# A change to a kernel

A Trainium2 kernel in raw Bass. Each change is traced through the code before it is run; then its result is given, and at the end why.

## The inputs

From the reference program:

~~~python
kernel_name = 'mk_vit_tower_d1_tok_img1024_r4_e19257'
~~~

The reference program's inputs, by name, type and shape:

~~~text
x: float32 [32, 3, 64, 64]
L0_tok_W: float32 [256, 768]
L0_tok_b: float32 [256]
L0_tok_pos_emb: float32 [16, 256]
L0_attn_W_kqv: float32 [256, 768]
L0_attn_b_kqv: float32 [768]
L0_attn_W_proj: float32 [256, 256]
L0_attn_b_proj: float32 [256]
L0_attn_slopes: float32 [16]
L0_ffn_fast_b: float32 [16, 16]
L0_ffn_w_fc: float32 [1024, 256]
L0_ffn_w_proj: float32 [256, 1024]
L0_ffn_u: float32 [1024, 16]
L0_ffn_v: float32 [16, 256]
L0_ffn_gate: float32 []
~~~

## The kernel

This version passes the check below. Parts that the changes do not touch are left out, as marked.

~~~python
from contextlib import ExitStack
import numpy as np
import concourse.bass as bass
from concourse import mybir
F32 = mybir.dt.float32
F32R = mybir.dt.float32r
BF16 = mybir.dt.bfloat16
ALU = mybir.AluOpType
ACT = mybir.ActivationFunctionType
AX = mybir.AxisListType
P = 128
IMAGES, CH, IMG, PATCH = 32, 3, 64, 16
SIDE = IMG // PATCH
S = SIDE * SIDE
TOK = IMAGES * S
FEAT = CH * PATCH * PATCH
E = 256
H, D = 16, 16
HID, RANK = 1024, 16
KF, KE, KH = FEAT // P, E // P, HID // P
HALVES = 2
HT = TOK // HALVES
BH = HT // P
BLOCKS = TOK // P
IPB = P // S
HPG = P // D
GRP = H // HPG
PAIR = 32
PAIRS_H = HT // PAIR
PPB = P // PAIR
IMG_H = HT // S
QUAD = 4
NEG_INF = -1e30
EPS = 1e-5
SCORES = GRP * IMG_H
FOLD = 4 * 2 * RANK
C_ID = 0
C_DUO = C_ID + P
C_QUAD = C_DUO + 2
C_REL = C_QUAD + QUAD
C_NEG = C_REL + S
C_IMG = C_NEG + S
C_SLOPE = C_IMG + 2
C_GATE = C_SLOPE + H
C_QB = C_GATE + 1
C_KB = C_QB + GRP
C_VB = C_KB + GRP
C_END = C_VB + GRP
def build_program(nc, head, pos, tail, consts, w_q, w_k, w_v, w_fc, w_mlp, w_proj, proj_bias, u_t0, v_t0,
                  out_t):
    with ExitStack() as ctx:
        def sb(name, shape, dt=F32):
            return ctx.enter_context(nc.sbuf_tensor(name, shape, dt))
        def sem(name):
            return ctx.enter_context(nc.semaphore(name))
        psum = ctx.enter_context(nc.psum_tensor("psum", [P, 8, 512], F32))
        bank = [psum[:, i, :] for i in range(8)]
# ... lines 58 to 64 left out
        fc_sb = sb("fc_sb", [P, KH, E])
        mlp_sb = sb("mlp_sb", [P, KE, HID])
# ... lines 67 to 74 left out
        img_mask = const_sb[:, C_IMG:C_IMG + 2]
# ... lines 76 to 82 left out
        table_junk = sb("table_junk", [P, 1])
        eps_sb = sb("eps_sb", [P, 1])
# ... lines 85 to 92 left out
        fc_sum = sb("fc_sum", [P, KH])
        mlp_sum = sb("mlp_sum", [P, KE])
        fc_scale = sb("fc_scale", [P, 4, KH])
        mlp_scale = sb("mlp_scale", [P, 3, KE])
        fc_over = sb("fc_over", [P, KH, E], BF16)
        fc_under = sb("fc_under", [P, KH, E], BF16)
        mlp_over = sb("mlp_over", [P, KE, HID], BF16)
        mlp_under = sb("mlp_under", [P, KE, HID], BF16)
# ... lines 101 to 104 left out
        u_t = sb("u_t", [FOLD, HID], F32R)
# ... lines 106 to 120 left out
        prob = sb("prob", [P, HALVES, SCORES, S])
        prob_n = sb("prob_n", [P, SCORES, 2, S])
# ... lines 123 to 125 left out
        srec = sb("srec", [P, HALVES, SCORES])
# ... lines 127 to 130 left out
        RING, PART_RING = 4, 3
# ... lines 132 to 137 left out
        out_sb = tail_sb[:, :, :, :].rearrange("p b k t -> p (b k t)")[:, 0:HALVES * KE * HT].rearrange(
            "p (f m t) -> p f m t", f=HALVES, m=KE)
        tok_ps = [bank[b][:, 0:E] for b in range(BLOCKS)]
        zt_ps = [bank[4], bank[5]]
        q_ps = [bank[6], bank[3]]
        k_ps = [bank[7], bank[7]]
        v_ps = [bank[0], bank[6]]
        s_ps = [psum[:, 1:3, 0:HT], psum[:, 4:6, 0:HT]]
        vf_ps = bank[0][:, 0:KE * RANK]
        y_ps = [psum[:, 0:4, 0:HT], psum[:, 4:8, 0:HT]]
        o_ps = [bank[b][:, 0:E] for b in (0, 1, 4, 5)]
        fct_ps = [psum[:, i:i + 2, :] for i in (6, 2)]
        ut_ps = [bank[4], bank[5]]
        mlpt_ps = [psum[:, i:i + 2, :] for i in (2, 6)]
        z2t_ps = [bank[2], bank[3]]
        h2t_ps = [bank[3], bank[6]]
        low_ps = [bank[1][:, 0:HT], bank[4][:, 0:HT]]
        FCB = [bank[i] for i in (0, 2, 1, 0, 5, 1, 2, 0)]
        mlp_ps = [[bank[7][:, m * HT:(m + 1) * HT] for m in range(KE)],
                  [bank[3][:, 0:HT], bank[6][:, 0:HT]]]
        head_in = [sem(f"head_in{i}") for i in range(KF)]
        pos_in = sem("pos_in")
        tail_in = [sem(f"tail_in{i}") for i in range(BH)]
        const_in = sem("const_in")
        q_in, k_in, v_in = sem("q_in"), sem("k_in"), sem("v_in")
        fc_in = [sem(f"fc_in{i}") for i in range(2)]
        mlp_in = [sem(f"mlp_in{i}") for i in range(KE)]
        u_in, v0_in = sem("u_in"), sem("v0_in")
        proj_in = sem("proj_in")
        proj_bias_in = sem("proj_bias_in")
        out_done = sem("out_done")
        warm_set = sem("warm_set")
        eps_set = sem("eps_set")
        q_zero = sem("q_zero")
        posb_done = sem("posb_done")
        identr_done = sem("identr_done")
        identbf_done = sem("identbf_done")
        alibi_step = sem("alibi_step")
        q_w_hi, k_w_hi, v_w_hi = sem("q_w_hi"), sem("k_w_hi"), sem("v_w_hi")
        q_w_lo, k_w_lo, v_w_lo = sem("q_w_lo"), sem("k_w_lo"), sem("v_w_lo")
        fold_step = sem("fold_step")
        fc_summed, fc_summed_act = sem("fc_summed"), sem("fc_summed_act")
        fc_scaled = sem("fc_scaled")
        mlp_summed = sem("mlp_summed")
        mlp_scaled = sem("mlp_scaled")
        fc_over_act, fc_over_dve, fc_under_pool = sem("fc_over_act"), sem("fc_over_dve"), sem("fc_under_pool")
        mlp_over_pool, mlp_under_pool = sem("mlp_over_pool"), sem("mlp_under_pool")
        fct_turned = sem("fct_turned")
        fct_ready = sem("fct_ready")
        mlpt_turned = sem("mlpt_turned")
        mlpt_ready = sem("mlpt_ready")
        vf_done, vf_copied = sem("vf_done"), sem("vf_copied")
        u_step = sem("u_step")
        ut_turned = sem("ut_turned")
        ut_ready = sem("ut_ready")
        tok_done = sem("tok_done")
        h1_ready = sem("h1_ready")
        bn1 = sem("bn1")
        var1 = sem("var1")
# ... lines 197 to 205 left out
        v_done = sem("v_done")
        q_copied = sem("q_copied")
        k_copied = sem("k_copied")
# ... lines 209 to 211 left out
        v_copied = sem("v_copied")
        s_done = sem("s_done")
        max_ready = sem("max_ready")
        shift_ready = sem("shift_ready")
# ... lines 216 to 218 left out
        norm_ready = sem("norm_ready")
        pt_ready = sem("pt_ready")
        y_done = sem("y_done")
        duo_ready = sem("duo_ready")
# ... lines 223 to 226 left out
        var2 = sem("var2")
        std2 = sem("std2")
# ... lines 229 to 247 left out
        WARM_PRODUCTS = 14
        STEPS = KH // 2
        LAST = KF - 2
        Q, K, V = 0, 1, 2
        FC_DVE = 2
        @block.sync
        def _(sp):
# ... lines 255 to 265 left out
            for i in range(2):
                half = slice(i * KH // 2, (i + 1) * KH // 2)
                sp.dma_start(fc_sb[:, half, :], w_fc[:, half, :]).then_inc(fc_in[i], 16)
            sp.dma_start(proj_bias_sb[:, :], proj_bias.broadcast_to([P, E])).then_inc(proj_bias_in, 16)
            for o in range(KE):
                sp.dma_start(mlp_sb[:, o, :], w_mlp[:, o, :]).then_inc(mlp_in[o], 16)
            sp.dma_start(u_sb[:, :, :], u_t0).then_inc(u_in, 16)
            sp.dma_start(proj_sb[:, :, :], w_proj).then_inc(proj_in, 16)
# ... lines 274 to 280 left out
        def _(pe):
            def embed(k, b):
                lhs = head_sb[:, k, b * P:(b + 1) * P] if b < BH else tail_sb[:, b - BH, k, :]
                return pe.matmul(tok_ps[b], lhs, head_sb[:, k, HT:HT + E], start=k == 0, stop=k == KF - 1)
            def turn(f, src, dst, ready, signal):
                for b in range(BH):
                    pe.wait_ge(ready, f * BH + b + 1)
                    for k in range(KE):
                        mm = pe.transpose(dst[:, k * HT + b * P:k * HT + (b + 1) * P],
                                          src[:, f * BH + b, k * P:(k + 1) * P], ident)
                mm.then_inc(signal, 1)
# ... lines 292 to 304 left out
            def query(f):
                qkv(f, Q, q_ps, q_w_hi, q_w_lo, q_done)
            def key(f):
                qkv(f, K, k_ps, k_w_hi, k_w_lo, k_done)
            def value(f):
                pe.wait_ge(v_w_hi, 1)
                pe.wait_ge(v_w_lo, 1)
                pe.wait_ge(zt_hi_ready, f + 1)
                pe.wait_ge(zt_lo_ready, f + 1)
                for b in range(BH):
                    t = slice(b * P, (b + 1) * P)
                    for k in range(KE):
                        hi, lo = kqv_hi[:, V, k, :], kqv_lo[:, V, k, :]
                        for i, (part, w) in enumerate(((zt_hi, hi), (zt_hi, lo), (zt_lo, hi))):
                            mm = pe.matmul(v_ps[f][:, b * E:(b + 1) * E], part[f][:, k, t], w,
                                           start=k == 0 and i == 0, stop=k == KE - 1 and i == 2)
                mm.then_inc(v_done, 1)
            def score_bias(f):
                pe.wait_ge(alibi_step, 4)
                pe.wait_ge(identr_done, 1)
                for r in range(2):
                    for i, part in enumerate((alibi_hi, alibi_lo)):
                        bias = part[:, r * HPG:(r + 1) * HPG, :].rearrange("p (o h) s -> p o (h s)", o=1)
                        pe.matmul(s_ps[f][:, r, :], ident_r[:, :], bias.broadcast_to([P, BH, HPG * S]),
                                  start=i == 0, stop=False, skip_group_check=True)
            def scores(f):
                pe.wait_ge(q_copied, f + 1)
                pe.wait_ge(k_spread_act, f + 1)
                pe.wait_ge(k_spread_dve, f + 1)
                pe.wait_ge(k_spread_pool, f + 1)
                for b in range(BH):
                    for g in range(GRP):
                        c = (b * GRP + g) * QUAD * S
                        for j in range(PPB):
                            n = b * PPB + j
                            for i in range(2):
                                for r in range(2):
                                    rows = slice(r * 64, (r + 1) * 64)
                                    mm = pe.matmul(
                                        s_ps[f][j * PAIR:(j + 1) * PAIR, r, c:c + QUAD * S],
                                        q_pad[rows, f, g * PAIRS_H + n, 2 * i:2 * i + 2, :],
                                        k_spread[rows, f, g * IMG_H + 2 * n + i, :, :],
                                        start=False, stop=True, skip_group_check=True)
                mm.then_inc(s_done, 1)
            def values(f):
                pe.wait_ge(v_copied, f + 1)
                for b in range(BH):
                    pe.wait_ge(pt_ready, f * BH + b + 1)
                    for g in range(GRP):
                        for i in range(QUAD):
                            r, h = divmod(2 * i, QUAD)
                            c = (g * BH + b) * 2 * PAIR
                            e = g * P + i * PAIR
                            for j in range(PPB):
                                keys = slice(j * PAIR, (j + 1) * PAIR)
                                mm = pe.matmul(y_ps[f][i * PAIR:(i + 1) * PAIR, j, c:c + 2 * PAIR],
                                               v_sb2[keys, f, b, e:e + PAIR],
                                               prob_t[keys, f, r, b, g * QUAD + h:g * QUAD + h + 2, :],
                                               start=True, stop=True)
                mm.then_inc(y_done, 1)
            def project(f):
                pe.wait_ge(proj_in, 16)
                pe.wait_ge(yt_ready, f + 1)
                for b in range(BH):
                    for g in range(GRP):
                        mm = pe.matmul(o_ps[f * BH + b], yt[:, f, g, b * P:(b + 1) * P], proj_sb[:, g, :],
                                       start=g == 0, stop=g == GRP - 1)
                    mm.then_inc(o_done, 1)
            def fold_v():
                pe.wait_ge(v0_in, 16)
                for k in range(KE):
                    mm = pe.matmul(vf_ps[:, k * RANK:(k + 1) * RANK], v_sb[:, k * P:(k + 1) * P], v_sb[:, E:E + RANK],
                                   start=True, stop=True)
                mm.then_inc(vf_done, 1)
            def turn_u():
                pe.wait_ge(u_step, 6)
                for i in range(2):
                    for m in range(4):
                        mm = pe.transpose(ut_ps[i][:, m * P:(m + 1) * P],
                                          u_fold[:, 4 * i + m, :, :, :, :].bitcast(F32), ident)
                    mm.then_inc(ut_turned, 1)
            def turn_fc(i):
                pe.wait_ge(identbf_done, 1)
                pe.wait_ge(fc_under_pool, KH // 2 * (i + 1))
                pe.wait_ge(fc_over_dve, FC_DVE)
                pe.wait_ge(fc_over_act, KH // 2 * (i + 1) - FC_DVE)
                for k in range(KE):
                    for m in range(4):
                        for n, part in enumerate((fc_over, fc_under)):
                            mm = pe.matmul(fct_ps[i][:, k, m * P:(m + 1) * P], part[:, 4 * i + m, k * P:(k + 1) * P],
                                           ident_bf[:, :], start=n == 0, stop=n == 1)
                mm.then_inc(fct_turned, 1)
            def turn_mlp(i):
                pe.wait_ge(mlp_over_pool, KE)
                pe.wait_ge(mlp_under_pool, KE)
                for m in range(4):
                    h = slice((4 * i + m) * P, (4 * i + m + 1) * P)
                    for o in range(KE):
                        c = (m % 2 * KE + o) * P
                        for n, part in enumerate((mlp_over, mlp_under)):
                            mm = pe.matmul(mlpt_ps[i][:, m // 2, c:c + P], part[:, o, h], ident_bf[:, :],
                                           start=n == 0, stop=n == 1)
                mm.then_inc(mlpt_turned, 1)
            def low_rank(f):
                pe.wait_ge(fold_step, 3)
                pe.wait_ge(z2t_hi_ready, f + 1)
                pe.wait_ge(z2t_lo_ready, f + 1)
                for k in range(KE):
                    for i, part in enumerate((z2t_hi, z2t_lo)):
                        mm = pe.matmul(low_ps[f], v_fold[:, k, :, :, :], part[f][:, k, :],
                                       start=k == 0 and i == 0, stop=k == KE - 1 and i == 1)
                mm.then_inc(low_done, 1)
            def hidden_main(f, j):
                n = f * STEPS + j
                pe.wait_ge(fct_ready, j // 2 + 1)
                for a in range(2):
                    m = 2 * j + a
                    for k in range(KE):
                        for i, part in enumerate((z2t_hi, z2t_lo)):
                            pe.matmul(FCB[n][:, a * HT:(a + 1) * HT], fc_t[:, k, m * P:(m + 1) * P],
                                      part[f][:, k, :], start=a == 0 and k == 0 and i == 0, stop=False,
                                      skip_group_check=True)
            def hidden_low(f, j):
                pe.wait_ge(ut_ready, 2)
                pe.wait_ge(low_ready, f + 1)
                n = f * STEPS + j
                for a in range(2):
                    m = 2 * j + a
                    mm = pe.matmul(FCB[n][:, a * HT:(a + 1) * HT], u_t[:, m * P:(m + 1) * P],
                                   low_t[:, f, :], start=False, stop=True, skip_group_check=True)
                mm.then_inc(fc_done, 1)
            def hidden(f, j):
                hidden_main(f, j)
                hidden_low(f, j)
# ... lines 439 to 480 left out
            query(0)
            fold_v()
            turn(1, z, zt_ps[1], z1_ready, zt_turned)
            pe.wait_ge(vf_copied, 1)
            value(0)
            score_bias(0)
            scores(0)
            pe.wait_ge(k_copied, 1)
            key(1)
            query(1)
            pe.wait_ge(q_copied, 1)
            value(1)
            score_bias(1)
            scores(1)
            pe.wait_ge(shift_ready, 1)
            pe.wait_ge(q_copied, 2)
            pe.wait_ge(v_copied, 1)
            values(0)
            pe.wait_ge(v_copied, 2)
            turn_fc(0)
            pe.wait_ge(shift_ready, 2)
            turn_u()
            pe.wait_ge(duo_ready, 3)
            turn_fc(1)
            project(0)
            pe.wait_ge(fct_ready, 2)
            turn_mlp(0)
            pe.wait_ge(ut_ready, 2)
            values(1)
            pe.wait_ge(mlpt_ready, 1)
            turn(0, z, z2t_ps[0], z2_ready, z2t_turned)
            turn(0, h2, h2t_ps[0], h2_ready, h2t_turned)
            low_rank(0)
            hidden_main(0, 0)
            hidden_main(0, 1)
            hidden_low(0, 0)
            project(1)
            hidden_low(0, 1)
            turn_mlp(1)
            hidden(0, 2)
            pe.wait_ge(h2t_ready, 1)
            turn(1, z, z2t_ps[1], z2_ready, z2t_turned)
            pe.wait_ge(relu_ready, 2)
            hidden(0, 3)
            pe.wait_ge(mlpt_ready, 2)
            turn(1, h2, h2t_ps[1], h2_ready, h2t_turned)
            mlp_out(0, 0)
# ... lines 528 to 544 left out
        def _(act):
            act.wait_ge(eps_set, 1)
            nc.scalar.activation(table_junk[:, :], eps_sb[:, :], ACT.Sqrt)
            def norm_std(b, which, var_ready, std_ready):
                act.wait_ge(var_ready, b + 1)
                nc.scalar.activation(std[:, which, b:b + 1], mv[:, which, b, 1:2], ACT.Sqrt,
                                     bias=eps_sb[:, 0:1]).then_inc(std_ready, 1)
            def weight_high(which, arrived, ready):
                act.wait_ge(arrived, 16)
                nc.scalar.activation(kqv_hi[:, which, :, :], kqv_sb[:, which, :, :], ACT.Copy).then_inc(ready, 1)
            def copy_out(dst, src, turned, count, ready):
                act.wait_ge(turned, count)
                nc.scalar.activation(dst, src, ACT.Copy).then_inc(ready, 1)
            def fc_overs(tiles):
                act.wait_ge(fc_scaled, 3)
                for m in tiles:
                    nc.scalar.activation(fc_over[:, m, :], fc_sb[:, m, :], ACT.Relu,
                                         bias=fc_scale[:, 2, m:m + 1]).then_inc(fc_over_act, 1)
            def fc_sums(tiles):
                act.wait_ge(fc_in[1], 16)
                for m in tiles:
                    if m > tiles[0]:
                        act.wait_ge(fc_summed_act, m - tiles[0])
                    nc.scalar.activation(mlp_under[:, 0, 0:E], fc_sb[:, m, :], ACT.Abs,
                                         accum_out=fc_sum[:, m:m + 1]).then_inc(fc_summed_act, 1)
            def mlp_sums(o):
                act.wait_ge(mlp_in[o], 16)
                if o > 0:
                    act.wait_ge(mlp_summed, o)
                nc.scalar.activation(mlp_over[:, 0, :], mlp_sb[:, o, :], ACT.Abs,
                                     accum_out=mlp_sum[:, o:o + 1]).then_inc(mlp_summed, 1)
            def fc_signs(i):
                act.wait_ge(fct_turned, i + 1)
                nc.scalar.activation(fc_t[:, :, i * 512:(i + 1) * 512], fct_ps[i], ACT.Sign).then_inc(fct_ready, 1)
            def mlp_signs(i):
                act.wait_ge(mlpt_turned, i + 1)
                nc.scalar.activation(mlp_t[:, 4 * i:4 * i + 4, :].rearrange("p (a b) e -> p a (b e)", a=2), mlpt_ps[i],
                                     ACT.Sign).then_inc(mlpt_ready, 1)
            def query_copy(f):
                act.wait_ge(const_in, 16)
                act.wait_ge(q_zero, 1)
                act.wait_ge(q_done, f + 1)
                for g in range(GRP):
                    src = q_ps[f][:, g * HT:(g + 1) * HT].rearrange("p (n i s) -> p n i s", i=2, s=S)
                    last = nc.scalar.activation(q_pad[:, f, g * PAIRS_H:(g + 1) * PAIRS_H, 0:4:3, :], src,
                                                ACT.Identity, bias=q_bias[:, g:g + 1])
                last.then_inc(q_copied, 1)
            def key_copy(f):
                act.wait_ge(k_done, f + 1)
                for g in range(GRP):
                    last = nc.scalar.activation(k_sb[:, f, g, :], k_ps[f][:, g * HT:(g + 1) * HT],
                                                ACT.Identity, bias=k_bias[:, g:g + 1])
                last.then_inc(k_copied, 1)
            def key_spread(f, heads):
                act.wait_ge(k_copied, f + 1)
                src = k_sb[:, f, :, :].rearrange("p g (n s) -> p (g n) s", s=S)
                for h in heads:
                    last = nc.scalar.activation(k_spread[:, f, :, h, :], src, ACT.Copy, scale=quad_mask[:, h:h + 1])
                last.then_inc(k_spread_act, 1)
            def exponentials(f):
                act.wait_ge(shift_ready, f + 1)
                nc.scalar.activation(prob[:, f, :, :], shifted[:, f, :, :], ACT.Exp,
                                     scale=float(D) ** -0.5).then_inc(prob_ready, 1)
            def value_copy(f):
                act.wait_ge(v_done, f + 1)
                nc.scalar.activation(v_sb2[:, f, :, :], v_ps[f].rearrange("p (b e) -> p b e", b=BH),
                                     ACT.Copy).then_inc(v_copied, 1)
            def duo_rows(f):
                act.wait_ge(y_done, f + 1)
                if f > 0:
                    act.wait_ge(yt_ready, f)
                src = y_ps[f].rearrange("p j (g b h q) -> p g j b h q", g=GRP, h=2, q=PAIR)
                dst = y_duo[:, :, :, :, :, :].rearrange("p h g b j q -> p h g j b q")
                for g in range(GRP):
                    nc.scalar.activation(dst[:, 0, g], src[:, g, :, :, 0, :], ACT.Identity, scale=duo_mask[:, 0:1],
                                         bias=v_bias[:, g:g + 1]).then_inc(duo_ready, 1)
                src = y_ps[f].rearrange("p j (c h q) -> p j c h q", h=2, q=PAIR)
                dst = y_duo[:, 1, :, :, :, :].rearrange("p g b j q -> p j (g b) q")
                nc.scalar.activation(dst, src[:, :, :, 1, :], ACT.Copy, scale=duo_mask[:, 1:2]).then_inc(duo_ready, 1)
            norm_std(0, 0, var1, std1)
            norm_std(1, 0, var1, std1)
            weight_high(K, k_in, k_w_hi)
            weight_high(Q, q_in, q_w_hi)
            copy_out(zt_hi[0][:, :, :], zt_ps[0][:, :], zt_turned, 1, zt_hi_ready)
            norm_std(2, 0, var1, std1)
            weight_high(V, v_in, v_w_hi)
            norm_std(3, 0, var1, std1)
            key_spread(0, (0,))
            query_copy(0)
            copy_out(vf_sb[:, :, :], vf_ps.rearrange("p (k r) -> p k r", r=RANK), vf_done, 1, vf_copied)
            copy_out(zt_hi[1][:, :, :], zt_ps[1][:, :], zt_turned, 2, zt_hi_ready)
            fc_sums(range(KH // 2, KH))
            value_copy(0)
            nc.scalar.activation(table_junk[:, :], eps_sb[:, :], ACT.Exp)
            exponentials(0)
            mlp_sums(0)
            mlp_sums(1)
            key_copy(1)
            key_spread(1, (0,))
            query_copy(1)
            value_copy(1)
            fc_overs(range(FC_DVE, KH))
            exponentials(1)
            duo_rows(0)
            fc_signs(0)
            for i in range(2):
                copy_out(u_t[:, i * 512:(i + 1) * 512], ut_ps[i], ut_turned, i + 1, ut_ready)
            fc_signs(1)
            nc.scalar.activation(table_junk[:, :], eps_sb[:, :], ACT.Sqrt)
            norm_std(0, 1, var2, std2)
            norm_std(1, 1, var2, std2)
            mlp_signs(0)
            copy_out(z2t_hi[0][:, :, :], z2t_ps[0][:, :], z2t_turned, 1, z2t_hi_ready)
            duo_rows(1)
            def low_high(f):
                act.wait_ge(low_done, f + 1)
                nc.scalar.activation(low_t[:, f, :], low_ps[f], ACT.Copy).then_inc(low_hi_ready, 1)
            def squares(n):
                f, j = divmod(n, STEPS)
                free = n - PART_RING
                if free >= STEPS:
                    act.wait_ge(sq_ready, free - STEPS + 1)
                elif free >= 0:
                    act.wait_ge(sq_pool, free + 1)
                act.wait_ge(fc_done, n + 1)
                part = relu[:, n % PART_RING, :, :]
                for a in range(2):
                    m = 2 * j + a
                    nc.scalar.activation(part[:, a, :], FCB[n][:, a * HT:(a + 1) * HT],
                                         ACT.Relu, scale=fc_scale[:, 0, m:m + 1]).then_inc(relu_ready, 1)
                if n >= RING:
                    act.wait_ge(mlp_step, n - RING + 1)
                act.wait_ge(relu_ready, 2 * n + 2)
                nc.scalar.activation(sq_hi[:, n % RING, :, :], part, ACT.Square).then_inc(sq_hi_ready, 1)
            low_high(0)
# ... lines 680 to 690 left out
        def _(dve):
            dve.memset(warm[:, :], 0.0).then_inc(warm_set, 1)
            dve.memset(eps_sb[:, :], EPS).then_inc(eps_set, 1)
            def fc_sums(i):
                tiles = slice(i * KH // 2, (i + 1) * KH // 2)
                dve.wait_ge(fc_in[i], 16)
                dve.tensor_reduce(fc_sum[:, tiles], fc_sb[:, tiles, :], AX.X, ALU.add,
                                  apply_absolute_value=True).then_inc(fc_summed, 1)
            def scales(sums, scale, n, length, summed, scaled):
                dve.wait_ge(summed, n)
                dve.tensor_scalar(scale[:, 0, :], sums[:, :], 1.0 / length, EPS, ALU.mult,
                                  ALU.max).then_inc(scaled, 1)
                dve.wait_ge(scaled, 1)
                dve.tensor_scalar(scale[:, 1, :], scale[:, 0, :], 0.5, None, ALU.mult).then_inc(scaled, 1)
                dve.tensor_scalar(scale[:, 2, :], scale[:, 0, :], -0.5, None, ALU.mult).then_inc(scaled, 1)
            def fc_overs(tiles):
                dve.wait_ge(fc_scaled, 3)
                for m in tiles:
                    dve.tensor_scalar(fc_over[:, m, :], fc_sb[:, m, :], fc_scale[:, 1, m:m + 1],
                                      fc_scale[:, 2, m:m + 1], ALU.max, ALU.add).then_inc(fc_over_dve, 1)
            def stats(b, which, hidden_state, src, other, src_done, h_sem, bn_sem, var_sem):
                dve.wait_ge(src_done, b + 1)
                dve.tensor_tensor(hidden_state[:, b, :], src, other, ALU.add).then_inc(h_sem, 1)
                dve.wait_ge(h_sem, b + 1)
                dve.bn_stats(bn6[:, which, b, :], hidden_state[:, b, :]).then_inc(bn_sem, 1)
                dve.wait_ge(bn_sem, b + 1)
                dve.bn_aggr(mv[:, which, b, :], bn6[:, which, b, :]).then_inc(var_sem, 1)
            def normalise(b, which, hidden_state, std_sem, rstd_sem, z_sem):
                dve.wait_ge(std_sem, b + 1)
                dve.reciprocal(rstd[:, which, b:b + 1], std[:, which, b:b + 1]).then_inc(rstd_sem, 1)
                dve.wait_ge(rstd_sem, b + 1)
                dve.tensor_scalar(z[:, b, :], hidden_state[:, b, :], mv[:, which, b, 0:1], rstd[:, which, b:b + 1],
                                  ALU.subtract, ALU.mult).then_inc(z_sem, 1)
            def stats1(b):
                stats(b, 0, h1, tok_ps[b], posb, tok_done, h1_ready, bn1, var1)
            def normalise1(b):
                normalise(b, 0, h1, std1, rstd1, z1_ready)
            def stats2(b):
                dve.wait_ge(residual_ready, b // BH + 1)
                stats(b, 1, h2, o_ps[b], h1[:, b, :], o_done, h2_ready, bn2, var2)
            def normalise2(b):
                normalise(b, 1, h2, std2, rstd2, z2_ready)
            def low_part(dst, src, hi, count, hi_ready, signal):
                dve.wait_ge(hi_ready, count)
                dve.tensor_tensor(dst, src, hi.bitcast(F32), ALU.subtract).then_inc(signal, 1)
            def zt_low(f):
                low_part(zt_lo[f][:, :, :], zt_ps[f][:, :].rearrange("p (k t) -> p k t", k=KE), zt_hi[f][:, :, :],
                         f + 1, zt_hi_ready, zt_lo_ready)
            def z2t_low(f):
                low_part(z2t_lo[f][:, :, :], z2t_ps[f][:, :].rearrange("p (k t) -> p k t", k=KE),
                         z2t_hi[f][:, :, :], f + 1, z2t_hi_ready, z2t_lo_ready)
            def key_copy(f):
                dve.wait_ge(k_done, f + 1)
                dve.tensor_tensor(k_sb[:, f, :, :], k_ps[f].rearrange("p (g t) -> p g t", g=GRP),
                                  k_bias.rearrange("p (g o) -> p g o", o=1).broadcast_to([P, GRP, HT]),
                                  ALU.add).then_inc(k_copied, 1)
            def key_spread(f, heads):
                dve.wait_ge(k_copied, f + 1)
                src = k_sb[:, f, :, :].rearrange("p g (n s) -> p (g n) s", s=S)
                for h in heads:
                    last = dve.tensor_scalar(k_spread[:, f, :, h, :], src, quad_mask[:, h:h + 1], None, ALU.mult)
                last.then_inc(k_spread_dve, 1)
            def per_row(t, f):
                return t[:, f, :].rearrange("p (n o) -> p n o", o=1).broadcast_to([P, SCORES, S])
            def softmax_shift(f):
                dve.wait_ge(s_done, f + 1)
                rows_ = s_ps[f].rearrange("p r (n s) -> p r n s", s=S)
                max_ = smax[:, f, :].rearrange("p (r n o) -> p r n o", r=2, o=1)
                dve.tensor_reduce(max_[:, :, :, 0], rows_, AX.X, ALU.max).then_inc(max_ready, 1)
                dve.wait_ge(max_ready, f + 1)
                dve.tensor_tensor(shifted[:, f, :, :].rearrange("p (r n) s -> p r n s", r=2), rows_,
                                  max_.broadcast_to([P, 2, SCORES // 2, S]), ALU.subtract).then_inc(shift_ready, 1)
            def softmax_sum(f):
                dve.wait_ge(prob_ready, f + 1)
                dve.tensor_reduce(ssum[:, f, :], prob[:, f, :, :], AX.X, ALU.add).then_inc(sum_ready, 1)
                dve.wait_ge(sum_ready, f + 1)
                dve.reciprocal(srec[:, f, :], ssum[:, f, :]).then_inc(recip_ready, 1)
            def softmax_divide(f):
                dve.wait_ge(recip_ready, f + 1)
                if f > 0:
                    dve.wait_ge(pt_ready, BH * f)
                for i in range(2):
                    dve.scalar_tensor_tensor(prob_n[:, :, i, :], prob[:, f, :, :], img_mask[:, i:i + 1],
                                             per_row(srec, f), ALU.mult, ALU.mult).then_inc(norm_ready, 1)
            def softmax_turn(f):
                dve.wait_ge(norm_ready, 2 * f + 2)
                src = prob_n[:, :, :, :].rearrange("p (r b h) i s -> p r b h (i s)", r=2, b=BH)
                for b in range(BH):
                    dve.transpose(prob_t[:, f, :, b, :, :], src[:, :, b, :, :]).then_inc(pt_ready, 1)
            def rows_sum(f):
                dve.wait_ge(duo_ready, 3 * f + 3)
                even, odd = (y_duo[:, h, :, :, :, :].rearrange("p g b j q -> p (g b j q)") for h in range(2))
                dve.tensor_tensor(yt[:, f, :, :].rearrange("p g t -> p (g t)"), even, odd,
                                  ALU.add).then_inc(yt_ready, 1)
            def low_rank_factors():
                dve.wait_ge(u_in, 16)
                dve.wait_ge(fc_scaled, 1)
                dve.reciprocal(fc_scale[:, 3, :], fc_scale[:, 0, :]).then_inc(u_step, 1)
                dve.wait_ge(u_step, 1)
                recip = fc_scale[:, 3, :].rearrange("p (m o) -> p m o", o=1).broadcast_to([P, KH, RANK])
                dve.scalar_tensor_tensor(u_scaled[:, :, :], u_sb[:, :, :], gate, recip,
                                         ALU.mult, ALU.mult).then_inc(u_step, 1)
            def low_low(f):
                dve.wait_ge(low_hi_ready, f + 1)
                rows = slice(FOLD // 2, FOLD)
                dve.tensor_tensor(low_t[rows, f, :], low_ps[f][rows, :], low_t[rows, f, :].bitcast(F32),
                                  ALU.subtract).then_inc(low_ready, 1)
            def result(f, m):
                if f == 1 and m == 0:
                    dve.wait_ge(mlp_tile, 2)
                else:
                    dve.wait_ge(mlp_step, STEPS * (f + 1))
                dve.wait_ge(h2t_ready, f + 1)
                dve.scalar_tensor_tensor(out_sb[:, f, m, :], mlp_ps[f][m], mlp_scale[:, 0, m:m + 1],
                                         h2_t[:, f, m, :], ALU.mult, ALU.add).then_inc(out_ready, 1)
            def square(n):
                r = n % PART_RING
                dve.wait_ge(relu_ready, 2 * n + 2)
                if n - PART_RING < STEPS:
                    dve.wait_ge(sq_lo_pool, n - PART_RING + 1)
                dve.tensor_tensor(sq[:, r, :, :], relu[:, r, :, :], relu[:, r, :, :], ALU.mult).then_inc(sq_ready, 1)
            def square_low(n):
                if n >= RING:
                    dve.wait_ge(mlp_step, n - RING + 1)
                dve.wait_ge(sq_ready, n - STEPS + 1)
                low_part(sq_lo[:, n % RING, :, :], sq[:, n % PART_RING, :, :], sq_hi[:, n % RING, :, :], n + 1,
                         sq_hi_ready, sq_lo_ready)
            def tokens_copy(f):
                dve.wait_ge(h2t_turned, f + 1)
                dve.tensor_copy(h2_t[:, f, :, :], h2t_ps[f].rearrange("p (k t) -> p k t", k=KE)).then_inc(h2t_ready, 1)
            dve.wait_ge(posb_done, 1)
            stats1(0)
            stats1(1)
            normalise1(0)
            normalise1(1)
            zt_low(0)
            stats1(2)
            normalise1(2)
            fc_sums(0)
            stats1(3)
            key_copy(0)
            normalise1(3)
            key_spread(0, (2, 3))
            zt_low(1)
            softmax_shift(0)
            dve.wait_ge(fc_summed_act, KH // 2)
            scales(fc_sum, fc_scale, 1, E, fc_summed, fc_scaled)
            low_rank_factors()
            softmax_sum(0)
            softmax_divide(0)
            softmax_turn(0)
            scales(mlp_sum, mlp_scale, KE, HID, mlp_summed, mlp_scaled)
            key_spread(1, (3,))
            fc_overs(range(FC_DVE))
            softmax_shift(1)
            softmax_sum(1)
            softmax_divide(1)
            rows_sum(0)
            softmax_turn(1)
            stats2(0)
            stats2(1)
            normalise2(0)
            normalise2(1)
            z2t_low(0)
            low_low(0)
            rows_sum(1)
            tokens_copy(0)
            stats2(2)
            stats2(3)
            normalise2(2)
            normalise2(3)
            z2t_low(1)
            low_low(1)
            tokens_copy(1)
            for n in range(STEPS, HALVES * STEPS):
                square(n)
# ... lines 867 to 871 left out
        def _(pool):
            pool.memset(q_pad[:, :, :, :, :], 0.0).then_inc(q_zero, 1)
            pool.wait_ge(pos_in, 16)
            pool.tensor_tensor(posb, pos_sb[:, 0, :], pos_sb[:, 1, :], ALU.add).then_inc(posb_done, 1)
            def bias_tables():
                pool.wait_ge(const_in, 16)
                rel_, neg_ = (t.rearrange("p (o s) -> p o s", o=1).broadcast_to([P, H, S]) for t in (rel, neg))
                pool.tensor_scalar(ident_r[:, :], ident, 1.0, 1.0, ALU.mult, ALU.mult).then_inc(identr_done, 1)
                pool.tensor_scalar(ident_bf[:, :], ident, 1.0, 1.0, ALU.mult, ALU.mult).then_inc(identbf_done, 1)
                pool.tensor_tensor(alibi[:, :, :], rel_, slope.rearrange("p (h o) -> p h o", o=1).broadcast_to(
                    [P, H, S]), ALU.mult).then_inc(alibi_step, 1)
                pool.wait_ge(alibi_step, 1)
                pool.tensor_tensor(alibi[:, :, :], alibi[:, :, :], neg_, ALU.add).then_inc(alibi_step, 1)
            def bias_parts():
                pool.wait_ge(alibi_step, 2)
                pool.tensor_scalar(alibi_hi[:, :, :], alibi[:, :, :], 1.0, 1.0, ALU.mult,
                                   ALU.mult).then_inc(alibi_step, 1)
                pool.wait_ge(alibi_step, 3)
                pool.tensor_tensor(alibi_lo[:, :, :], alibi[:, :, :], alibi_hi[:, :, :].bitcast(F32),
                                   ALU.subtract).then_inc(alibi_step, 1)
            def weight_low(which, hi_ready, signal):
                pool.wait_ge(hi_ready, 1)
                pool.tensor_tensor(kqv_lo[:, which, :, :], kqv_sb[:, which, :, :],
                                   kqv_hi[:, which, :, :].bitcast(F32), ALU.subtract).then_inc(signal, 1)
            weight_low(K, k_w_hi, k_w_lo)
            weight_low(Q, q_w_hi, q_w_lo)
            bias_tables()
            bias_parts()
            def residual(f):
                pool.wait_ge(proj_bias_in, 16)
                pool.wait_ge(z1_ready, BH * (f + 1))
                rows_ = h1[:, f * BH:(f + 1) * BH, :]
                pool.tensor_tensor(rows_, rows_, proj_bias_sb[:, :].rearrange("p (o e) -> p o e", o=1).broadcast_to(
                    [P, BH, E]), ALU.add).then_inc(residual_ready, 1)
            def key_spread(f, heads):
                pool.wait_ge(k_copied, f + 1)
                src = k_sb[:, f, :, :].rearrange("p g (n s) -> p (g n) s", s=S)
                for h in heads:
                    last = pool.tensor_scalar(k_spread[:, f, :, h, :], src, quad_mask[:, h:h + 1], 1.0,
                                              ALU.mult, ALU.mult)
                last.then_inc(k_spread_pool, 1)
            def square(n):
                r = n % PART_RING
                pool.wait_ge(relu_ready, 2 * n + 2)
                if n >= PART_RING:
                    pool.wait_ge(sq_lo_pool, n - PART_RING + 1)
                pool.tensor_tensor(sq[:, r, :, :], relu[:, r, :, :], relu[:, r, :, :],
                                   ALU.mult).then_inc(sq_pool, 1)
                pool.wait_ge(sq_pool, n + 1)
                pool.wait_ge(sq_hi_ready, n + 1)
                if n >= RING:
                    pool.wait_ge(mlp_step, n - RING + 1)
                pool.tensor_tensor(sq_lo[:, n % RING, :, :], sq[:, r, :, :], sq_hi[:, n % RING, :, :].bitcast(F32),
                                   ALU.subtract).then_inc(sq_lo_pool, 1)
            def unders(w, scale, dst, tiles, scaled, signal):
                pool.wait_ge(scaled, 3)
                for m in tiles:
                    pool.tensor_scalar(dst[:, m, :], w[:, m, :], scale[:, 2, m:m + 1], scale[:, 1, m:m + 1],
                                       ALU.min, ALU.add).then_inc(signal, 1)
            def mlp_overs():
                pool.wait_ge(mlp_scaled, 3)
                for o in range(KE):
                    pool.tensor_scalar(mlp_over[:, o, :], mlp_sb[:, o, :], mlp_scale[:, 1, o:o + 1],
                                       mlp_scale[:, 2, o:o + 1], ALU.max, ALU.add).then_inc(mlp_over_pool, 1)
            def value_factors():
                pool.wait_ge(vf_copied, 1)
                hi, lo = v_fold[:, :, 0, 0, :], v_fold[:, :, 0, 1, :]
                pool.tensor_scalar(hi, vf_sb[:, :, :], 1.0, 1.0, ALU.mult, ALU.mult).then_inc(fold_step, 1)
                pool.wait_ge(fold_step, 1)
                pool.tensor_tensor(lo, vf_sb[:, :, :], hi.bitcast(F32), ALU.subtract).then_inc(fold_step, 1)
                pool.wait_ge(fold_step, 2)
                for i in range(1, 4):
                    last = pool.tensor_scalar(v_fold[:, :, i, :, :], v_fold[:, :, 0, :, :].bitcast(F32), 1.0, 1.0,
                                              ALU.mult, ALU.mult)
                last.then_inc(fold_step, 1)
            def hidden_factors():
                hi, lo = u_fold[:, :, 0, 0, 0, :], u_fold[:, :, 0, 1, 0, :]
                pool.wait_ge(u_step, 2)
                pool.tensor_scalar(hi, u_scaled[:, :, :], 1.0, 1.0, ALU.mult, ALU.mult).then_inc(u_step, 1)
                pool.wait_ge(u_step, 3)
                pool.tensor_tensor(lo, u_scaled[:, :, :], hi.bitcast(F32), ALU.subtract).then_inc(u_step, 1)
                pool.wait_ge(u_step, 4)
                pool.tensor_scalar(u_fold[:, :, 0, :, 1, :], u_fold[:, :, 0, :, 0, :].bitcast(F32), 1.0, 1.0,
                                   ALU.mult, ALU.mult).then_inc(u_step, 1)
                pool.wait_ge(u_step, 5)
                pool.tensor_scalar(u_fold[:, :, 1, :, :, :].rearrange("p m a b r -> p m (a b r)"),
                                   u_fold[:, :, 0, :, :, :].rearrange("p m a b r -> p m (a b r)").bitcast(F32),
                                   1.0, 1.0, ALU.mult, ALU.mult).then_inc(u_step, 1)
            key_spread(0, (1,))
            weight_low(V, v_w_hi, v_w_lo)
            unders(fc_sb, fc_scale, fc_under, range(KH), fc_scaled, fc_under_pool)
            value_factors()
            key_spread(1, (1, 2))
            unders(mlp_sb, mlp_scale, mlp_under, range(KE), mlp_scaled, mlp_under_pool)
            hidden_factors()
            residual(0)
            mlp_overs()
            residual(1)
            for n in range(STEPS):
                square(n)
def shape_constants():
    p = np.arange(P)
    key, query = np.arange(S)[None, :], (p % S)[:, None]
    seen = key <= query
    c = np.zeros((P, C_END), np.float32)
    c[:, C_ID:C_ID + P] = np.eye(P)
    c[:, C_DUO:C_DUO + 2] = p[:, None] // D % 2 == np.arange(2)[None, :]
    c[:, C_QUAD:C_QUAD + QUAD] = p[:, None] // D % QUAD == np.arange(QUAD)[None, :]
    c[:, C_IMG:C_IMG + 2] = p[:, None] // S % 2 == np.arange(2)[None, :]
    c[:, C_REL:C_REL + S] = D ** 0.5 * np.where(seen, key - query, 0)
    c[:, C_NEG:C_NEG + S] = np.where(seen, 0.0, D ** 0.5 * NEG_INF)
    return c
def kernel(x, L0_tok_W, L0_tok_b, L0_tok_pos_emb, L0_attn_W_kqv, L0_attn_b_kqv, L0_attn_W_proj,
# ... lines 985 to 989 left out
    def by_partition(w):
        return w.reshape(-1, P, w.shape[-1]).transpose(1, 0, 2)
# ... lines 992 to 1001 left out
    arrays = {
        "head": np.concatenate([x_t[:, :, 0:HT], by_partition(a(L0_tok_W).T)], axis=2),
        "pos": np.stack([np.tile(a(L0_tok_pos_emb), (IPB, 1)), np.tile(a(L0_tok_b), (P, 1))], axis=1),
# ... lines 1005 to 1016 left out
    args = {n: nc.dram_tensor(n, t.shape, mybir.dt.from_np(t.dtype), kind="ExternalInput").ap()
            for n, t in arrays.items()}
    out_t = nc.dram_tensor("out_t", (E, TOK), F32, kind="ExternalOutput").ap()
# ... lines 1020 to 1023 left out
~~~

## The check

Each version is built for the chip and then run in the instruction-level simulator with its race detector on. The run must end, and the outputs must be finite and agree with the reference within bounds. A version can fail by a data race, a semaphore race, a deadlock, NaN or inf, wrong values, a read of memory that it has not written, or a refusal by the build. The simulator fills memory that was never written with NaN and refuses most reads of bytes that still belong to an earlier tile. The race detector takes semaphore waits and drains, with what follows from them, as order. Queue order serves between TensorE's matmuls and transposes, except in the row-tile case below; on another engine it does not order a compute instruction's write after an earlier compute instruction's read, whatever the distance. It also counts as data races, when nothing orders them, two engines on one PSUM bank and 32-partition quadrant, reads included; two matmuls from different row tiles of one tiling mode into one bank and quadrant; and two Pool instructions in which different Q7 cores both read or both write the same 16 partitions, the cores being counted from each operand's start partition. A wait on an engine's compute instruction covers its earlier compute instructions. Most reads of SBUF or PSUM bytes last written under another tensor's name are refused, padding included.

## Change 1, to the kernel above

~~~diff
--- before.py
+++ after.py
@@ -147,8 +147,8 @@
         y_ps = [psum[:, 0:4, 0:HT], psum[:, 4:8, 0:HT]]
         o_ps = [bank[b][:, 0:E] for b in (0, 1, 4, 5)]
         fct_ps = [psum[:, i:i + 2, :] for i in (6, 2)]
-        ut_ps = [bank[4], bank[5]]
-        mlpt_ps = [psum[:, i:i + 2, :] for i in (2, 6)]
+        ut_ps = [bank[0], bank[1]]
+        mlpt_ps = [psum[:, i:i + 2, :] for i in (4, 6)]
         z2t_ps = [bank[2], bank[3]]
         h2t_ps = [bank[3], bank[6]]
         low_ps = [bank[1][:, 0:HT], bank[4][:, 0:HT]]
@@ -176,12 +176,12 @@
         q_w_hi, k_w_hi, v_w_hi = sem("q_w_hi"), sem("k_w_hi"), sem("v_w_hi")
         q_w_lo, k_w_lo, v_w_lo = sem("q_w_lo"), sem("k_w_lo"), sem("v_w_lo")
         fold_step = sem("fold_step")
-        fc_summed, fc_summed_act = sem("fc_summed"), sem("fc_summed_act")
+        fc_summed = sem("fc_summed")
         fc_scaled = sem("fc_scaled")
         mlp_summed = sem("mlp_summed")
         mlp_scaled = sem("mlp_scaled")
         fc_over_act, fc_over_dve, fc_under_pool = sem("fc_over_act"), sem("fc_over_dve"), sem("fc_under_pool")
-        mlp_over_pool, mlp_under_pool = sem("mlp_over_pool"), sem("mlp_under_pool")
+        mlp_over_act, mlp_over_pool, mlp_under_pool = sem("mlp_over_act"), sem("mlp_over_pool"), sem("mlp_under_pool")
         fct_turned = sem("fct_turned")
         fct_ready = sem("fct_ready")
         mlpt_turned = sem("mlpt_turned")
@@ -395,7 +395,8 @@
                                            ident_bf[:, :], start=n == 0, stop=n == 1)
                 mm.then_inc(fct_turned, 1)
             def turn_mlp(i):
-                pe.wait_ge(mlp_over_pool, KE)
+                pe.wait_ge(mlp_over_act, 1)
+                pe.wait_ge(mlp_over_pool, 1)
                 pe.wait_ge(mlp_under_pool, KE)
                 for m in range(4):
                     h = slice((4 * i + m) * P, (4 * i + m + 1) * P)
@@ -490,24 +491,24 @@
             query(1)
             pe.wait_ge(q_copied, 1)
             value(1)
+            pe.wait_ge(shift_ready, 1)
+            turn_u()
             score_bias(1)
             scores(1)
-            pe.wait_ge(shift_ready, 1)
+            pe.wait_ge(ut_ready, 2)
             pe.wait_ge(q_copied, 2)
-            pe.wait_ge(v_copied, 1)
             values(0)
             pe.wait_ge(v_copied, 2)
+            pe.wait_ge(k_copied, 2)
             turn_fc(0)
             pe.wait_ge(shift_ready, 2)
-            turn_u()
+            turn_mlp(0)
             pe.wait_ge(duo_ready, 3)
             turn_fc(1)
             project(0)
+            pe.wait_ge(mlpt_ready, 1)
+            values(1)
             pe.wait_ge(fct_ready, 2)
-            turn_mlp(0)
-            pe.wait_ge(ut_ready, 2)
-            values(1)
-            pe.wait_ge(mlpt_ready, 1)
             turn(0, z, z2t_ps[0], z2_ready, z2t_turned)
             turn(0, h2, h2t_ps[0], h2_ready, h2t_turned)
             low_rank(0)
@@ -560,13 +561,10 @@
                 for m in tiles:
                     nc.scalar.activation(fc_over[:, m, :], fc_sb[:, m, :], ACT.Relu,
                                          bias=fc_scale[:, 2, m:m + 1]).then_inc(fc_over_act, 1)
-            def fc_sums(tiles):
-                act.wait_ge(fc_in[1], 16)
-                for m in tiles:
-                    if m > tiles[0]:
-                        act.wait_ge(fc_summed_act, m - tiles[0])
-                    nc.scalar.activation(mlp_under[:, 0, 0:E], fc_sb[:, m, :], ACT.Abs,
-                                         accum_out=fc_sum[:, m:m + 1]).then_inc(fc_summed_act, 1)
+            def mlp_overs():
+                act.wait_ge(mlp_scaled, 3)
+                nc.scalar.activation(mlp_over[:, 0, :], mlp_sb[:, 0, :], ACT.Relu,
+                                     bias=mlp_scale[:, 2, 0:1]).then_inc(mlp_over_act, 1)
             def mlp_sums(o):
                 act.wait_ge(mlp_in[o], 16)
                 if o > 0:
@@ -633,27 +631,27 @@
             query_copy(0)
             copy_out(vf_sb[:, :, :], vf_ps.rearrange("p (k r) -> p k r", r=RANK), vf_done, 1, vf_copied)
             copy_out(zt_hi[1][:, :, :], zt_ps[1][:, :], zt_turned, 2, zt_hi_ready)
-            fc_sums(range(KH // 2, KH))
+            for o in range(KE):
+                mlp_sums(o)
             value_copy(0)
             nc.scalar.activation(table_junk[:, :], eps_sb[:, :], ACT.Exp)
             exponentials(0)
-            mlp_sums(0)
-            mlp_sums(1)
+            mlp_overs()
             key_copy(1)
             key_spread(1, (0,))
             query_copy(1)
             value_copy(1)
-            fc_overs(range(FC_DVE, KH))
-            exponentials(1)
-            duo_rows(0)
-            fc_signs(0)
             for i in range(2):
                 copy_out(u_t[:, i * 512:(i + 1) * 512], ut_ps[i], ut_turned, i + 1, ut_ready)
+            fc_overs(range(FC_DVE, KH))
+            duo_rows(0)
+            exponentials(1)
+            nc.scalar.activation(table_junk[:, :], eps_sb[:, :], ACT.Sqrt)
+            fc_signs(0)
+            mlp_signs(0)
             fc_signs(1)
-            nc.scalar.activation(table_junk[:, :], eps_sb[:, :], ACT.Sqrt)
             norm_std(0, 1, var2, std2)
             norm_std(1, 1, var2, std2)
-            mlp_signs(0)
             copy_out(z2t_hi[0][:, :, :], z2t_ps[0][:, :], z2t_turned, 1, z2t_hi_ready)
             duo_rows(1)
             def low_high(f):
@@ -826,31 +824,31 @@
             zt_low(0)
             stats1(2)
             normalise1(2)
-            fc_sums(0)
             stats1(3)
             key_copy(0)
             normalise1(3)
             key_spread(0, (2, 3))
+            fc_sums(0)
             zt_low(1)
+            fc_sums(1)
+            scales(fc_sum, fc_scale, 2, E, fc_summed, fc_scaled)
+            low_rank_factors()
+            scales(mlp_sum, mlp_scale, KE, HID, mlp_summed, mlp_scaled)
             softmax_shift(0)
-            dve.wait_ge(fc_summed_act, KH // 2)
-            scales(fc_sum, fc_scale, 1, E, fc_summed, fc_scaled)
-            low_rank_factors()
             softmax_sum(0)
             softmax_divide(0)
+            key_spread(1, (3,))
             softmax_turn(0)
-            scales(mlp_sum, mlp_scale, KE, HID, mlp_summed, mlp_scaled)
-            key_spread(1, (3,))
             fc_overs(range(FC_DVE))
             softmax_shift(1)
+            rows_sum(0)
             softmax_sum(1)
-            softmax_divide(1)
-            rows_sum(0)
-            softmax_turn(1)
             stats2(0)
             stats2(1)
+            softmax_divide(1)
             normalise2(0)
             normalise2(1)
+            softmax_turn(1)
             z2t_low(0)
             low_low(0)
             rows_sum(1)
@@ -893,9 +891,10 @@
                 pool.wait_ge(hi_ready, 1)
                 pool.tensor_tensor(kqv_lo[:, which, :, :], kqv_sb[:, which, :, :],
                                    kqv_hi[:, which, :, :].bitcast(F32), ALU.subtract).then_inc(signal, 1)
+            bias_tables()
             weight_low(K, k_w_hi, k_w_lo)
             weight_low(Q, q_w_hi, q_w_lo)
-            bias_tables()
+            weight_low(V, v_w_hi, v_w_lo)
             bias_parts()
             def residual(f):
                 pool.wait_ge(proj_bias_in, 16)
@@ -930,7 +929,7 @@
                                        ALU.min, ALU.add).then_inc(signal, 1)
             def mlp_overs():
                 pool.wait_ge(mlp_scaled, 3)
-                for o in range(KE):
+                for o in range(1, KE):
                     pool.tensor_scalar(mlp_over[:, o, :], mlp_sb[:, o, :], mlp_scale[:, 1, o:o + 1],
                                        mlp_scale[:, 2, o:o + 1], ALU.max, ALU.add).then_inc(mlp_over_pool, 1)
             def value_factors():
@@ -958,15 +957,15 @@
                                    u_fold[:, :, 0, :, :, :].rearrange("p m a b r -> p m (a b r)").bitcast(F32),
                                    1.0, 1.0, ALU.mult, ALU.mult).then_inc(u_step, 1)
             key_spread(0, (1,))
-            weight_low(V, v_w_hi, v_w_lo)
-            unders(fc_sb, fc_scale, fc_under, range(KH), fc_scaled, fc_under_pool)
             value_factors()
+            residual(0)
+            residual(1)
+            hidden_factors()
+            unders(fc_sb, fc_scale, fc_under, range(KH // 2), fc_scaled, fc_under_pool)
             key_spread(1, (1, 2))
+            unders(fc_sb, fc_scale, fc_under, range(KH // 2, KH), fc_scaled, fc_under_pool)
             unders(mlp_sb, mlp_scale, mlp_under, range(KE), mlp_scaled, mlp_under_pool)
-            hidden_factors()
-            residual(0)
             mlp_overs()
-            residual(1)
             for n in range(STEPS):
                 square(n)
 def shape_constants():
~~~

### Trace

1. The diff in order.
   - `ut_ps` moves from banks 4,5 to 0,1. `mlpt_ps[0]` moves from banks 2,3 to 4,5.
   - `fc_summed_act` goes and `mlp_over_act` arrives. `turn_mlp` waits for one ACT and one Pool tile.
   - PE: `turn_u` moves ahead of `score_bias(1)`, `turn_mlp(0)` moves before `turn_fc(1)`, `values(1)` moves, and the explicit `v_copied, 1` wait goes. The wait for `k_copied, 2` is new, and those for `ut_ready, 2` and `mlpt_ready, 1` are moved.
   - ACT: `fc_sums` is dropped, `mlp_overs` is added, `mlp_sums` runs before `value_copy(0)`, and the copies into `u_t` move up. `duo_rows(0)` precedes `exponentials(1)`.
   - DVE: both `fc_sums` halves run there, the scales precede `softmax_shift(0)`, and the second half is reordered.
   - Pool: `bias_tables`, `weight_low(V)`, the residuals and `hidden_factors` run earlier, `unders` is split, and `mlp_overs` covers only o=1.

2. Counts. DVE `fc_sums(0)` and `fc_sums(1)` raise `fc_summed` to 2, and `scales(fc_sum, fc_scale, 2, ...)` waits for 2. The slices are 0..3 and 4..7, so all eight columns are written. `mlp_over_act` reaches 1 and `mlp_over_pool` reaches 1 (o=1 only), which matches `turn_mlp`. `fc_under_pool` still reaches 4, then 8. `fc_over_act` reaches 6 and `fc_over_dve` reaches 2. These sums agree.

3. Does ACT `mlp_overs` have legal, written operands? It reads `mlp_sb[:, 0, :]`, whose `mlp_in[0]` was waited for in `mlp_sums(0)`. The bias `mlp_scale[:, 2, 0:1]` is a `[P, 1]` operand covered by `mlp_scaled, 3`. The result is relu(w - s/2) in BF16, which equals max(w, s/2) - s/2 as before. `mlp_over[:, 0, :]` was scratch for `mlp_sums`. Those writes are ordered by ACT → `mlp_summed` 2 → DVE scales → `mlp_scaled` 3 → ACT. Pool touches only row o=1. The scratch in `mlp_under` is no longer used. This place is sound.

4. Can the new order lock?
   - Early `turn_u` needs `u_step` 6. Pool reaches `hidden_factors` after `value_factors` (`vf_copied` 1) and both residuals (`z1_ready` 4, from DVE `normalise1(3)`). DVE raises `u_step` to 2 before `softmax_shift(0)`.
   - DVE's mlp scales need `mlp_summed` 2, which ACT gives before `value_copy(0)`. ACT `mlp_overs` needs `mlp_scaled` 3, which DVE gives without needing later ACT work.
   - `scores(1)` needs ACT, DVE and Pool spreads of half 1. DVE does `key_spread(1, (3,))` after `softmax_divide(0)`, which needs `exponentials(0)`. Pool spreads after four unders. None waits on `scores(1)`.
   - `values(1)` needs `pt_ready` 4. DVE turns half 1 after `normalise2(1)`, which needs `std2` 2, so ACT must pass `fc_signs(1)`. PE issues `turn_fc(1)` and `project(0)` before `values(1)`. `exponentials(1)` comes after `duo_rows(0)`, which needs only `values(0)`. No cycle appears in the printed lines.

5. Banks 4..7. `turn_mlp(0)` writes 4,5 after `shift_ready` 2, the last read of `s_ps[1]`. `turn_fc(0)` writes 6,7 after `v_copied` 2 (bank 6) and `k_copied` 2 (bank 7). `values(1)` writes 4..7 after `mlpt_ready` 1. Is `fct_ready` 1 needed as well? `fc_signs(0)` stands before `mlp_signs(0)` on ACT, and a wait on an engine's compute instruction covers its earlier compute instructions, so banks 6,7 are free.

6. Banks 2,3. `turn_fc(1)` writes them after `duo_ready` 3, when `y_ps[0]` has been read. `turn(0, z, ...)` then writes bank 2 and `turn(0, h2, ...)` bank 3 after `fct_ready` 2. `mlpt_ps[0]` is no longer there. Closed.

7. Banks 0,1, the new home of `ut_ps`. Bank 1 held `s_ps[0]` (`psum[:, 1:3, 0:HT]`). Both DVE reads finish by `shift_ready` 1, which PE waits for directly before `turn_u`. Bank 1 is free.

8. Bank 0 held `vf_ps` (read before `vf_copied` 1, waited for) and then `v_ps[0]`. `value(0)` writes the latter, and its reader is ACT `value_copy(0)`: `activation(v_sb2[:, f, :, :], v_ps[f]...)`, signalling `v_copied` 1. `turn_u` i=0 writes `ut_ps[0][:, m * P:(m + 1) * P]` for m=0..3, all 512 columns of bank 0 on 128 partitions. Does anything order the ACT read before that write?
   - PE's `v_copied` waits are in `values(0)`, just after it and in `values(1)`, all later than `turn_u`. `q_copied, 1` before `value(1)` is `query_copy(0)`, ahead of `value_copy(0)` on ACT. `value(1)` waits for `zt_hi_ready` 2, an ACT copy also ahead of it, and for `zt_lo_ready` 2 from DVE.

9. Indirect routes.
   - `shift_ready` 1 comes from DVE. Before it DVE has waited for `s_done` 1 (PE), `mlp_summed` 2 (ACT `mlp_sums(1)`, immediately before `value_copy(0)`), `zt_hi_ready` 2 and `std1`. The newest ACT instruction covered is `mlp_sums(1)`, which does not cover the following one.
   - `u_step` 6 comes from Pool. Before it Pool waits for `k_copied` 1 (the DVE copy of half 0), `vf_copied` 1, `v_w_hi` 1, `z1_ready` 4, and `u_step` values from DVE and itself. None comes from ACT at or after `value_copy(0)`. Pool `key_spread(1, ...)`, which waits for `k_copied` 2 from ACT, now follows `hidden_factors`.
   - The spread waits inside `scores(0)` are for half 0, where ACT's `key_spread(0, (0,))` precedes `value_copy(0)`.

10. Did the earlier version have that order? There `turn_u` wrote banks 4,5 after `shift_ready` 2 and followed `values(0)`, which writes bank 0 under its own `v_copied` 1. The removed wait duplicated the one inside `values(0)`, but a bank 0 write now comes before both. The body of `qkv` is partly left out; a `v_copied` wait inside it would close the gap, but none shows in the printed lines.

11. The ACT read and the PE write share bank 0 in every quadrant. The Trainium skill's page "PSUM — Partial Sum Buffer" says two engines on one bank and quadrant at once collide rather than being arbitrated. Real timing would probably let `value_copy(0)` finish first, since `u_step` 6 takes long, but the detector counts semaphore waits and drains, with what follows from them, not timing. The later `ut_ready, 2` wait protects `values(0)` from the copies into `u_t`, not this earlier pair.

12. Weighing: counts, liveness and the arithmetic close, and banks 1 to 7 hold. The unordered pair is `value_copy(0)` reading `v_ps[0]` against `turn_u` overwriting bank 0, and it depends on no particular schedule. The forecast is a data race on PSUM bank 0, with the unseen part of `qkv` as the small doubt.

Verdict before the run: it fails with a data race (chance of passing: 8 in 100).

### Result

The version failed with a data race.

~~~text
PsumBankConflict: PSUM bank conflict (core 0): PE WRITE(psum) and the earlier Activation READ(psum) both use PSUM bank 0, partitions 0-31, and nothing orders them: the earlier instruction is Activation instruction #17 and engine PE is only synchronized with Activation instructions through #16.
Prior Instruction I-903 : ACT Activation wait:S[v_done]>=1 out=[dt.float32@v_sb2_set:[[1024, 128], [1, 512]]] in=[dt.float32@psum_set:[[4096, 128], [1, 512]], 0, 1, 0] func=ActivationFunctionType.Copy  update:S[v_copied]++1
Current Instruction I-324 :  PE Matmult wait:S[u_step]>=6 out=[dt.float32@psum_set:[[4096, 128], [1, 128]]] in=[dt.float32@const_sb_set:[[191, 128], [1, 128]], dt.float32@u_fold_set:[[1024, 128], [1, 128]]] start_tensor_calc=True stop_tensor_calc=True is_transpose=True tile_size=(128, 128) tile_position=(0, 0) 
~~~

## Trying a fix

Step 8 of the trace found this. I-324 is `turn_u`'s first transpose into bank 0, which carries the wait for `u_step` 6. I-903, Activation #17, is `value_copy(0)` signalling `v_copied`. Synchronization only through #16 matches step 9, where `mlp_sums(1)` is the last covered instruction.

~~~diff
--- before.py
+++ after.py
@@ -493,4 +493,5 @@
             value(1)
             pe.wait_ge(shift_ready, 1)
+            pe.wait_ge(v_copied, 1)
             turn_u()
             score_bias(1)
~~~

The wait for `v_copied` 1 puts the read of `v_ps[0]` before every write of `ut_ps[0]`. It cannot lock: `value_copy(0)` needs `v_done` 1, already issued by PE, and ACT's earlier `mlp_sums` need only their inputs and each other. Bank 1 is covered by `shift_ready` 1. The remaining risk is a race hidden by this early stop, in the reordered second half or among left-out lines. Chance of passing: 88 in 100.

The patched version passed the check.

The pass confirms that this was the only fault the check met, and `turn_u` stays in its early place. The wait cures the fault. It forbids the transposes to start while `value_copy(0)` is still reading bank 0, an overlap that the shared bank never allowed. The other reordered parts passed together and none was tested alone. The patched version was not run on a chip.

## Why change 1 failed

The deciding rule comes from the check and from the Trainium skill's page "PSUM — Partial Sum Buffer": accesses by two engines to one bank and quadrant must be ordered, which here means by semaphore waits or drains and what follows from them. Before the change, `turn_u` wrote banks 4 and 5, after `values(0)` and `shift_ready` 2. By that page a chip does not arbitrate: an overlap raises `PSUM_COLLISION` and the colliding reads mostly get wrong data. A transpose that landed before the copy would replace V values.

The trace in hindsight. The forecast before the run was right. Steps 8 and 9 decided it and hold: the first named the pair on bank 0, the second the newest ACT instruction covered. The doubt in step 10 about left-out lines of `qkv` is settled: no wait there closed the gap for this pair. Step 11's remark that the copy would probably finish first is a guess about timing, which the run does not test. The patched version passes with `turn_u` in the same place, which supports the trace's clearing of the other bank moves, as far as the simulator goes.

To carry over. When a PSUM alias moves to another bank or its writer moves earlier, list every former tenant of that bank and find, for the last access to each by every other engine, a wait that covers that very instruction, directly or through other waits, and not just the one before it on the same engine.
